# A change to a kernel

A Trainium2 kernel in raw Bass. Each change is traced through the code before it is run; then its result is given, and at the end why.

## The inputs

From the reference program:

~~~python
kernel_name = 'mk_gnn_preln_d2_gnn_r64_6a6c5a'
~~~

The reference program's inputs, by name, type and shape:

~~~text
x: float32 [100000, 48]
src: int32 [25000]
dst: int32 [25000]
edge_attr_40: float32 [25000, 40]
edge_type_8: int32 [25000]
edge_weight: float32 [25000]
edge_weight1: float32 [25000, 1]
node_type_119: int32 [100000]
node_vec: float32 [100000]
L0_gnn_W1: float32 [48, 40]
L0_gnn_b1: float32 [48]
L0_gnn_W2: float32 [48, 48]
L0_gnn_b2: float32 [48]
L0_gnn_emb: float32 [119, 32]
L0_gnn_adaptW: float32 [32, 32]
L0_gnn_gamma: float32 [48]
L0_gnn_beta: float32 [48]
L1_gnn_weight1: float32 [8, 48, 48]
L1_gnn_weight2: float32 [8, 48, 48]
L1_gnn_bias1: float32 [48]
L1_gnn_bias2: float32 [48]
~~~

## The kernel

This version passes the check below. Parts that the changes do not touch are left out, as marked.

~~~python
from contextlib import ExitStack
import concourse.bass as bass
from concourse import mybir
import numpy as np
F32 = mybir.dt.float32
I32 = mybir.dt.int32
ALU = mybir.AluOpType
ACT = mybir.ActivationFunctionType
CONSTS = 13 * 16
AX_X = mybir.AxisListType.X
P = 128
N = 100000
E = 25000
H = 48
RAD = 40
NREL = 8
NTYPE = 119
GEMB = 32
CUTOFF = 6.0
EPS = 1e-5
TILES = 4
BE = TILES * P
NBLOCK = -(-E // BE)
NR = 16
NP = NBLOCK * P * NR
NULL = N
DUMP = NP - 2 * P
assert NULL < DUMP and NP >= N
TW = H + 2
AW = H + 1
G1 = 2 * TILES + NR
G2 = TILES + NR
KW = (G2 + TILES) * H
CW1 = NREL * H
KC = CW1 // P
OFF = -1.0e30
ADDS = 16 * TILES
HALF = 64
SLOTS = 4
ROUNDS = NBLOCK // SLOTS
ZERO_SLOTS = 4
ZERO_ROUNDS = NBLOCK // ZERO_SLOTS
ZERO_1 = ZERO_ROUNDS * 2 // 5
ZERO_2 = ZERO_ROUNDS * 3 // 5
LOOPS = NBLOCK // 2
assert NBLOCK == 2 * LOOPS + 1 == SLOTS * ROUNDS + 1 and CW1 == KC * P
def build(nc, table, edge_idx, edge_rows, edge_feat, dist, norm, rel, w1t, b1, w2b, embt, adaptt,
          gamma, beta, rw1, rb1, rw2, rb2, out):
    agg0 = nc.dram_tensor("agg0", [NP, AW], F32).ap()
    agg1 = nc.dram_tensor("agg1", [NP, H], F32).ap()
    kept = nc.dram_tensor("kept", [NBLOCK, P, KW], F32).ap()
    x_mid = nc.dram_tensor("x_mid", [NBLOCK, P, NR * H], F32).ap()
# ... lines 53 to 56 left out
    with ExitStack() as ctx:
        def sb(name, shape, dt=F32):
            return ctx.enter_context(nc.sbuf_tensor(name, shape, dt))
        def sem(name):
            return ctx.enter_context(nc.semaphore(name))
        def pair_of(make, name, *args):
            return [make(f"{name}_{s}", *args) for s in range(2)]
        def slots_of(make, name, *args):
            return [make(f"{name}_{s}", *args) for s in range(SLOTS)]
        ident = sb("ident", [P, P])
        iota_type = sb("iota_type", [P, NTYPE])
        iota_rel = sb("iota_rel", [P, NREL])
        earlier = sb("earlier", [P, 2 * P])
        dump_id = sb("dump_id", [P, TILES // 2, 2])
        zeros = sb("zeros", [P, NR * AW])
        bias_rows = sb("bias_rows", [P, NR, H])
        half_pi = sb("half_pi", [P, 1])
# ... lines 74 to 78 left out
        adaptt_sb = sb("adaptt_sb", [GEMB, GEMB])
        ada = sb("ada", [GEMB, NTYPE])
        q_sb = sb("q_sb", [NTYPE, NTYPE])
        gamma_b = sb("gamma_b", [P, H])
        beta_b = sb("beta_b", [P, H])
        rb2_b = sb("rb2_b", [P, H])
        rw1_sb = sb("rw1_sb", [H + NREL, CW1])
        rw2_sb = sb("rw2_sb", [P, KC, HALF])
        dist_sb = sb("dist_sb", [P, NBLOCK * TILES])
        cw_a = sb("cw_a", [P, NBLOCK * TILES])
        cw_b = sb("cw_b", [P, NBLOCK * TILES])
        cw_all = sb("cw_all", [P, NBLOCK * TILES])
        idx = pair_of(sb, "idx", [P, 2 * TILES], I32)
        rows = pair_of(sb, "rows", [P, BE], I32)
        feat = pair_of(sb, "feat", [RAD, BE])
        nodes = pair_of(sb, "nodes", [P, G1, TW])
        once = pair_of(sb, "once", [P, TILES], I32)
        kept_out = pair_of(sb, "kept_out", [P, G2 + TILES, H])
        sums = pair_of(sb, "sums", [P, TILES, AW])
        stats = sb("stats", [P, G1, 6])
        mean2 = sb("mean2", [P, G1])
# ... lines 100 to 110 left out
        same_a = pair_of(sb, "same_a", [P, 2, P])
        same_b = pair_of(sb, "same_b", [P, 2, 2 * P])
# ... lines 113 to 126 left out
        msg = sb("msg", [P, TILES, AW])
# ... lines 128 to 151 left out
        ysq = sb("ysq", [P, G2, H])
        yvar = sb("yvar", [P, G2])
        ystd = sb("ystd", [P, G2])
        yrstd = sb("yrstd", [P, G2])
        ynrm = sb("ynrm", [P, G2, H])
        ygam = sb("ygam", [P, G2, H])
        h2 = sb("h2", [P, TILES, H + NREL])
        h2n = sb("h2n", [P, TILES, H])
        h2_t = sb("h2_t", [H + NREL, BE])
        hid1 = sb("hid1", [P, KC, BE])
        msg1_t = sb("msg1_t", [P, BE // 2])
        msg1 = pair_of(sb, "msg1", [P, TILES, H])
        agg_last = slots_of(sb, "agg_last", [P, NR * H])
        x_beta = pair_of(sb, "x_beta", [P, NR, H])
        x_last = slots_of(sb, "x_last", [P, NR * H])
        out_sb = slots_of(sb, "out_sb", [P, NR * H])
        def psum(name, shape):
            return ctx.enter_context(nc.psum_tensor(name, shape, F32))
        ps_t = psum("ps_t", [P, 512])
        ps_q = psum("ps_q", [P, 512])
        ps_h = psum("ps_h", [P, 512])
        ps_m = psum("ps_m", [P, 512])
        ps_s = psum("ps_s", [P, 512])
        ps_k = [psum(f"ps_k{k}", [P, 512]) for k in range(KC)]
        consts_in = sem("consts_in")
        rw1_in = sem("rw1_in")
        rb1_in = sem("rb1_in")
        agg0_set = [sem(f"agg0_set_{k}") for k in range(ZERO_SLOTS)]
        agg1_set = sem("agg1_set")
        idx_in = pair_of(sem, "idx_in")
# ... lines 182 to 197 left out
        S = {n: sem(n) for n in names1 + names2}
# ... lines 199 to 211 left out
        pool_set = sem("pool_set")
# ... lines 213 to 218 left out
        pe_steps = sem("pe_steps")
        def hold(eng, steps, semaphore, value):
            eng.wait_ge(semaphore, value)
            eng.sem_inc(steps, 1)
        def ready(b):
            return b + 3
        def free1(b):
            return b + 2
        def free2(b):
            return b + 1
        def run(eng, block_body):
            with eng.Fori(0, ROUNDS) as i:
                for s in range(SLOTS):
                    block_body(i, s)
            block_body(ROUNDS, 0)
        def skewed(eng, turn):
            turn(0, 0, True, False, False, False)
            turn(0, 1, True, True, False, False)
            turn(1, 0, True, True, True, False)
            turn(1, 1, True, True, True, True)
            with eng.Fori(2, LOOPS) as i:
                turn(i, 0, True, True, True, True)
                turn(i, 1, True, True, True, True)
            turn(LOOPS, 0, True, True, True, True)
            turn(LOOPS, 1, False, True, True, True)
            turn(LOOPS + 1, 0, False, False, True, True)
            turn(LOOPS + 1, 1, False, False, False, True)
        def place(t):
            return (t % 2) * 2 + t // 2
        ps_hidden = [ps_h, ps_k[1]]
        def gate_rows(t):
            return (ps_m, ps_k[0])[t // 2][:, t % 2 * H:(t % 2 + 1) * H]
        blk = ctx.enter_context(nc.Block())
        @blk.sync
        def _(sp):
            def bc(a, n):
                return a.rearrange("(o n) -> o n", o=1).to_broadcast([P, n])
            def flat(a):
                return a.rearrange("o p w -> (o p) w")
            def zero_chunk(r, k, again):
                if again:
                    hold(sp, sp_steps, agg0_set[k], r * 16)
                sp.dma_start(flat(agg0_chunks[bass.ds(r * ZERO_SLOTS + k, 1)]), zeros[:, :]).then_inc(agg0_set[k], 16)
            def zero_rounds(first, last):
                with sp.Fori(first, last) as r:
                    for k in range(ZERO_SLOTS):
                        zero_chunk(r, k, True)
            def stage1_early(i, s):
                b = i * 2 + s
                hold(sp, sp_steps, S["h1_done"], free2(b))
                sp.dma_start(feat[s][:, :], edge_feat[bass.ds(b, 1)].rearrange("o f e -> (o f) e")).then_inc(feat_in[s], 16)
                hold(sp, sp_steps, S["stats_done"], free2(b))
                hold(sp, sp_steps, S["same_done"], free2(b))
                hold(sp, sp_steps, S["once_done"], free2(b))
                sp.dma_start(idx[s][:, :], flat(edge_idx[bass.ds(b, 1)])).then_inc(idx_in[s], 16)
                sp.dma_start(rows[s][:, :], edge_rows[bass.ds(b, 1), BE:2 * BE].to_broadcast([P, BE])).then_inc(rows_in[s], 16)
            def stage1_late(i, s):
                b = i * 2 + s
                hold(sp, sp_steps, S["msg_done"], free2(b))
                hold(sp, sp_steps, S["hid_done"], free2(b))
                sp.dma_start(nodes[s][:, 2 * TILES:G1, :].rearrange("p r w -> p (r w)"),
                             flat(table_chunks[bass.ds(b, 1)])).then_inc(chunk_in[s], 16)
            def stage1_store(i, s):
                b = i * 2 + s
                sp.dma_start(flat(agg1_chunks[bass.ds(b, 1)]), bias_rows[:, :, :].rearrange("p r w -> p (r w)")).then_inc(agg1_set, 16)
                hold(sp, sp_steps, S["kept_done"], ready(b))
                sp.dma_start(flat(kept[bass.ds(b, 1)]), kept_out[s][:, :, :].rearrange("p r w -> p (r w)")).then_inc(kept_stored[s], 16)
            for s in range(2):
                stage1_early(0, s)
                stage1_late(0, s)
            sp.wait_ge(pool_set, 1)
            for k in range(ZERO_SLOTS):
                zero_chunk(0, k, False)
# ... lines 292 to 294 left out
            sp.dma_start(w1t_sb[:, :], w1t).then_inc(consts_in, 16)
            for h in (0, HALF):
                sp.dma_start(b1_sb[h:h + H, :], b1.rearrange("(n o) -> n o", o=1)).then_inc(consts_in, 16)
                sp.dma_start(w2b_sb[h:h + H + 1, :], w2b).then_inc(consts_in, 16)
            sp.dma_start(gamma_b[:, :], bc(gamma, H)).then_inc(consts_in, 16)
            sp.dma_start(beta_b[:, :], bc(beta, H)).then_inc(consts_in, 16)
            sp.dma_start(rb2_b[:, :], bc(rb2, H)).then_inc(consts_in, 16)
            sp.dma_start(norm_all[:, :], norm).then_inc(consts_in, 16)
            sp.dma_start(rel_all[:, :], rel).then_inc(consts_in, 16)
            zero_rounds(1, ZERO_1)
            stage1_early(1, 0)
            zero_rounds(ZERO_1, ZERO_2)
            stage1_late(1, 0)
            stage1_early(1, 1)
            zero_rounds(ZERO_2, ZERO_ROUNDS)
            for k in range(NBLOCK - ZERO_ROUNDS * ZERO_SLOTS):
                zero_chunk(ZERO_ROUNDS, k, True)
            sp.wait_ge(pool_set, 12)
            sp.dma_start(rw1_sb[0:H, :], rw1).then_inc(rw1_in, 16)
            sp.dma_start(rw2_sb[:, :, 0:H], rw2.rearrange("(k p) h -> p k h", p=P)).then_inc(rw1_in, 16)
            for r in range(NREL):
                sp.dma_start(rw1_sb[H + r:H + r + 1, r * H:(r + 1) * H], rb1.rearrange("(o n) -> o n", o=1)).then_inc(rb1_in, 16)
            sp.wait_ge(vec_set, 3)
            stage1_store(0, 0)
            stage1_late(1, 1)
            with sp.Fori(2, LOOPS) as i:
                stage1_early(i, 0)
                stage1_store(i - 2, 1)
# ... lines 323 to 336 left out
            def stage2_idx(i, s):
                b = i * 2 + s
                hold(sp, sp_steps, S["tot_done"], free2(b))
                sp.dma_start(idx[s][:, :], flat(edge_idx[bass.ds(b, 1)])).then_inc(idx2_in[s], 16)
            def stage2_rows(i, s):
                b = i * 2 + s
                hold(sp, sp_steps, S["same1_done"], free2(b))
                hold(sp, sp_steps, S["once1_done"], free2(b))
                sp.dma_start(rows[s][:, :], edge_rows[bass.ds(b, 1), 0:BE].to_broadcast([P, BE])).then_inc(rows2_in[s], 16)
                sp.dma_start(dkey[s][:, :], flat(edge_idx[bass.ds(b, 1), :, 0:TILES])).then_inc(rows2_in[s], 16)
            def stage2_chunk(i, s, first):
                b = i * 2 + s
                hold(sp, sp_steps, S["x2_done"], free2(b))
                if not first:
                    hold(sp, sp_steps, x_stored[s], i * 16)
                sp.dma_start(agg_in[s][:, TILES:G2, :].rearrange("p r w -> p (r w)"),
                             flat(agg0_chunks[bass.ds(b, 1)])).then_inc(agg_chunk_in[s], 16)
                sp.dma_start(kept_in[s][:, :, :].rearrange("p r w -> p (r w)"), flat(kept[bass.ds(b, 1)])).then_inc(kept_got[s], 16)
                sp.dma_start(chunk_x[s][:, :, :].rearrange("p r w -> p (r w)"), flat(table_chunks[bass.ds(b, 1)])).then_inc(kept_got[s], 16)
            def stage2_store(i, s):
                b = i * 2 + s
                hold(sp, sp_steps, S["x2_done"], ready(b))
                sp.dma_start(flat(x_mid[bass.ds(b, 1)]), x2[s][:, TILES:G2, :].rearrange("p r w -> p (r w)")).then_inc(x_stored[s], 16)
# ... lines 360 to 380 left out
            def stage3_loads(i, s, first):
                b = i * SLOTS + s
                if not first:
                    hold(sp, sp_steps, out_done, b - SLOTS + 3)
                    hold(sp, sp_steps, out_stored[s], i * 16)
                sp.dma_start(agg_last[s][:, :], flat(agg1_chunks[bass.ds(b, 1)])).then_inc(last_in[s], 16)
                sp.dma_start(x_last[s][:, :], flat(x_mid[bass.ds(b, 1)])).then_inc(last_in[s], 16)
            for s in range(SLOTS):
                stage3_loads(0, s, True)
            with sp.Fori(1, ROUNDS) as i:
                for s in range(SLOTS):
                    stage3_loads(i, s, False)
            stage3_loads(ROUNDS, 0, False)
            for s in range(SLOTS):
                sp.wait_ge(out_stored[s], 16 * (ROUNDS + (s == 0)))
        @blk.gpsimd
        def _(pool):
            nc.gpsimd.memset(zeros[:, :], 0.0).then_inc(pool_set, 1)
            nc.gpsimd.memset(ident[:, :], 0.0).then_inc(pool_set, 1)
            nc.gpsimd.memset(earlier[:, :], 1.0).then_inc(pool_set, 1)
            nc.gpsimd.memset(rw1_sb[:, :], OFF).then_inc(pool_set, 1)
            nc.gpsimd.memset(gate_in[0][:, :], 1.0).then_inc(pool_set, 1)
            nc.gpsimd.memset(gate_in[1][:, :], 1.0).then_inc(pool_set, 1)
            nc.gpsimd.memset(rw2_sb[:, :, :], 0.0).then_inc(pool_set, 1)
            nc.gpsimd.memset(half_pi[:, :], float(np.pi / 2)).then_inc(pool_set, 1)
            nc.gpsimd.memset(eps[:, :], EPS).then_inc(pool_set, 1)
            nc.gpsimd.iota(iota_type[:, :], pattern=[[1, NTYPE]], base=0, channel_multiplier=0,
                           allow_small_or_imprecise_dtypes=True).then_inc(pool_set, 1)
            nc.gpsimd.iota(iota_rel[:, :], pattern=[[1, NREL]], base=0, channel_multiplier=0,
                           allow_small_or_imprecise_dtypes=True).then_inc(pool_set, 1)
            nc.gpsimd.iota(dump_id[:, :, :], pattern=[[0, TILES // 2], [P, 2]], base=DUMP, channel_multiplier=1,
                           allow_small_or_imprecise_dtypes=True).then_inc(pool_set, 1)
            pool.wait_ge(pool_set, 12)
            nc.gpsimd.affine_select(out=ident[:, :], in_=ident[:, :], compare_op=ALU.not_equal, fill=1.0, base=0,
                                    pattern=[[-1, P]], channel_multiplier=1).then_inc(pool_set, 1)
            nc.gpsimd.affine_select(out=earlier[:, P:2 * P], in_=earlier[:, P:2 * P], compare_op=ALU.is_gt, fill=0.0,
                                    base=0, pattern=[[-1, P]], channel_multiplier=1).then_inc(pool_set, 1)
            pool.sem_inc(adds0_done, 2)
            pool.sem_inc(adds1_done, 2)
            def was_added0(i, s):
                hold(pool, adds0_done, added0[s], (i + 1) * ADDS)
            def was_added1(i, s):
                hold(pool, adds1_done, added1[s], (i + 1) * ADDS)
            def gather_ends(i, s, half):
                b = i * 2 + s
                if half == 0:
                    hold(pool, pool_steps, idx_in[s], (i + 1) * 16)
                    hold(pool, pool_steps, S["hid_ends_done"], free2(b))
                    hold(pool, pool_steps, S["zdst_done"], free2(b))
                else:
                    hold(pool, pool_steps, S["msg_done"], free2(b))
                for t in range((1 - half) * TILES, (2 - half) * TILES):
                    pool.indirect_dma_start(nodes[s][:, t, :], None, table,
                                            bass.IndirectOffsetOnAxis(ap=idx[s][:, t:t + 1], axis=0)).then_inc(ends_in[s], 16)
            def add0(i, s, q):
                b = i * 2 + s
                if q == 0:
                    hold(pool, pool_steps, S["once_done"], ready(b))
                    hold(pool, pool_steps, S["sums_copied"], ready(b))
                else:
                    hold(pool, pool_steps, added0[s], i * ADDS + 32 * q)
                for t in (2 * q, 2 * q + 1):
                    pool.indirect_dma_start(agg0, bass.IndirectOffsetOnAxis(ap=once[s][:, t:t + 1], axis=0),
                                            sums[s][:, t, :], None, compute_op=ALU.add).then_inc(added0[s], 16)
# ... lines 445 to 450 left out
            for k in range(ZERO_SLOTS):
                pool.wait_ge(agg0_set[k], 16 * (ZERO_ROUNDS + (k < NBLOCK - ZERO_ROUNDS * ZERO_SLOTS)))
            add0(0, 0, 0)
            add0(0, 0, 1)
            def adds_and_gathers(i, more):
                was_added0(i - 1, 0)
                add0(i - 1, 1, 0)
                gather_ends(i, 1, 1)
                add0(i - 1, 1, 1)
                gather_ends(i + 1, 0, 0)
                was_added0(i - 1, 1)
                add0(i, 0, 0)
                gather_ends(i + 1, 0, 1)
                add0(i, 0, 1)
                if more:
                    gather_ends(i + 1, 1, 0)
# ... lines 467 to 474 left out
            add0(LOOPS, 0, 1)
            pool.wait_ge(added0[0], ADDS * (LOOPS + 1))
            def gather_agg0(i, s):
                b = i * 2 + s
                hold(pool, pool_steps, idx2_in[s], (i + 1) * 16)
                hold(pool, pool_steps, S["ydiv_done"], free2(b))
                for t in range(TILES):
                    pool.indirect_dma_start(agg_in[s][:, t, :], None, agg0,
                                            bass.IndirectOffsetOnAxis(ap=idx[s][:, TILES + t:TILES + t + 1], axis=0)).then_inc(agg_ends_in[s], 16)
            def add1(i, s):
                b = i * 2 + s
                hold(pool, pool_steps, S["once1_done"], ready(b))
                hold(pool, pool_steps, S["sums1_copied"], ready(b))
                for q in range(TILES // 2):
                    if q:
                        hold(pool, pool_steps, added1[s], i * ADDS + 32 * q)
                    for t in (2 * q, 2 * q + 1):
                        pool.indirect_dma_start(agg1, bass.IndirectOffsetOnAxis(ap=once1[s][:, t:t + 1], axis=0),
                                                sums1[s][:, t, :], None, compute_op=ALU.add).then_inc(added1[s], 16)
            for i, s in ((0, 0), (0, 1), (1, 0), (1, 1), (2, 0)):
                gather_agg0(i, s)
            pool.wait_ge(agg1_set, 16 * NBLOCK)
            gather_agg0(2, 1)
            add1(0, 0)
# ... lines 499 to 510 left out
            for i, s in ((LOOPS - 2, 1), (LOOPS - 1, 0), (LOOPS - 1, 1), (LOOPS, 0)):
                was_added1(*((i, 0) if s else (i - 1, 1)))
                add1(i, s)
            pool.wait_ge(added1[0], ADDS * (LOOPS + 1))
        @blk.tensor
        def _(pe):
            for n in ("onehot_t_done", "q_done", "h1_done", "gate_done", "sums_done",
                      "h2t_done", "k0_done", "k1_done", "k2_done", "m1_done", "m1t_done", "sums1_done"):
                pe.sem_inc(S[n], 2)
            pe.wait_ge(consts_in, CONSTS)
            nc.tensor.matmul(ps_t[0:GEMB, 0:NTYPE], adaptt_sb[:, :], embt_sb[:, :], start=True, stop=True).then_inc(pe_set, 1)
            pe.wait_ge(vec_set, 1)
            nc.tensor.matmul(ps_q[0:NTYPE, 0:NTYPE], embt_sb[:, :], ada[:, :], start=True, stop=True).then_inc(pe_set, 1)
            pe.wait_ge(pool_set, 14)
            pe.wait_ge(vec_set, 2)
            def h1(i, s):
                b = i * 2 + s
                hold(pe, pe_steps, feat_in[s], (i + 1) * 16)
                hold(pe, pe_steps, S["gate_in_done"], free2(b))
                for h in range(2):
                    last = nc.tensor.matmul(ps_hidden[s][HALF * h:HALF * h + H, 0:BE // 2], w1t_sb[:, :],
                                            feat[s][:, h * (BE // 2):(h + 1) * (BE // 2)], start=True, stop=True)
                last.then_inc(S["h1_done"], 1)
            def sums_of_pairs(s, width, m, at):
                for q in range(TILES // 2):
                    a = 2 * q
                    nc.tensor.matmul(ps_s[:, a * width:(a + 1) * width], same_a[s][:, q, :], m[:, at(a), :], start=True, stop=False)
                    nc.tensor.matmul(ps_s[:, a * width:(a + 1) * width], same_b[s][:, q, 0:P], m[:, at(a + 1), :], start=False, stop=True)
                    last = nc.tensor.matmul(ps_s[:, (a + 1) * width:(a + 2) * width], same_b[s][:, q, P:2 * P], m[:, at(a + 1), :],
                                            start=True, stop=True)
                return last
            def stage1(i, s):
                b = i * 2 + s
                hold(pe, pe_steps, S["onehot_done"], ready(b))
                hold(pe, pe_steps, S["onehot_copied"], free1(b))
                for t in range(TILES):
                    last = nc.tensor.transpose(ps_t[0:NTYPE, t * P:(t + 1) * P], onehot[:, t, :], ident[:, :])
                last.then_inc(S["onehot_t_done"], 1)
                hold(pe, pe_steps, S["onehot_copied"], ready(b))
                hold(pe, pe_steps, S["logit_done"], free1(b))
                for t in range(TILES):
                    last = nc.tensor.matmul(ps_q[:, t * NTYPE:(t + 1) * NTYPE], onehot_t[:, t, :], q_sb[:, :], start=True, stop=True)
                last.then_inc(S["q_done"], 1)
                hold(pe, pe_steps, S["gate_in_done"], ready(b))
                hold(pe, pe_steps, S["msg_done"], free1(b))
                for t in range(TILES):
                    h = HALF * (t // 2)
                    last = nc.tensor.matmul(gate_rows(t), gate_in[s][h:h + H + 1, t % 2 * P:(t % 2 + 1) * P],
                                            w2b_sb[h:h + H + 1, :], start=True, stop=True)
                last.then_inc(S["gate_done"], 1)
                hold(pe, pe_steps, S["same_done"], ready(b))
                hold(pe, pe_steps, S["msg_done"], ready(b))
                hold(pe, pe_steps, S["sums_copied"], free1(b))
                sums_of_pairs(s, AW, msg, lambda t: t).then_inc(S["sums_done"], 1)
            h1(0, 0)
            h1(0, 1)
            with pe.Fori(0, LOOPS - 1) as i:
                stage1(i, 0)
                stage1(i, 1)
                h1(i + 1, 0)
                h1(i + 1, 1)
            stage1(LOOPS - 1, 0)
            stage1(LOOPS - 1, 1)
            h1(LOOPS, 0)
            stage1(LOOPS, 0)
            pe.wait_ge(rw1_in, 32)
            pe.wait_ge(rb1_in, 16 * NREL)
            def stage2(i, s, y, e, d, f):
                b = i * 2 + s
                if e:
                    hold(pe, pe_steps, S["rel_done"], ready(b - 1))
                    hold(pe, pe_steps, S["h2_done"], ready(b - 1))
                    hold(pe, pe_steps, S["h2t_copied"], free1(b - 1))
                    for t in range(TILES):
                        last = nc.tensor.transpose(ps_t[0:H + NREL, t * P:(t + 1) * P], h2[:, t, :], ident[:, :])
                    last.then_inc(S["h2t_done"], 1)
                if d:
                    hold(pe, pe_steps, S["m1_copied"], ready(b - 2))
                    hold(pe, pe_steps, S["msg1_done"], free1(b - 2))
                    for t in range(TILES // 2):
                        last = nc.tensor.transpose(ps_q[:, t * P:(t + 1) * P], msg1_t[:, t * P:(t + 1) * P], ident[:, :])
                    last.then_inc(S["m1t_done"], 1)
                if f:
                    hold(pe, pe_steps, S["same1_done"], ready(b - 3))
                    hold(pe, pe_steps, S["msg1_done"], ready(b - 3))
                    hold(pe, pe_steps, S["sums1_copied"], free1(b - 3))
                    sums_of_pairs(1 - s, H, msg1[1 - s], place).then_inc(S["sums1_done"], 1)
                if e:
                    hold(pe, pe_steps, S["h2t_copied"], ready(b - 1))
                    for k in range(KC):
                        hold(pe, pe_steps, S[f"relu{k}_done"], free1(b - 1))
                        nc.tensor.matmul(ps_k[k][:, :], rw1_sb[:, k * P:(k + 1) * P], h2_t[:, :],
                                         start=True, stop=True).then_inc(S[f"k{k}_done"], 1)
                if e:
                    hold(pe, pe_steps, S["m1_copied"], free1(b - 1))
                    for k in range(KC):
                        hold(pe, pe_steps, S[f"relu{k}_done"], ready(b - 1))
                        for h in range(2):
                            last = nc.tensor.matmul(ps_m[HALF * h:HALF * (h + 1), 0:BE // 2], rw2_sb[:, k, :],
                                                    hid1[:, k, h * (BE // 2):(h + 1) * (BE // 2)], start=(k == 0), stop=(k == KC - 1))
                    last.then_inc(S["m1_done"], 1)
            skewed(pe, stage2)
        @blk.scalar
        def _(act):
            for n in ("onehot_copied", "gate_in_done", "std_done", "hid_ends_done", "hid_done", "sums_copied", "ysq_done",
                      "ystd_done", "esq_done", "estd_done", "h2_done", "h2t_copied", "relu0_done", "relu1_done",
                      "relu2_done", "m1_copied", "sums1_copied"):
                act.sem_inc(S[n], 2)
            act.wait_ge(pool_set, 12)
            act.wait_ge(vec_set, 4)
            nc.scalar.activation(cw_b[:, :], cw_a[:, :], ACT.Sin, bias=half_pi[:, :], scale=-float(np.pi) / CUTOFF).then_inc(act_set, 1)
            def gate_hidden(i, s):
                b = i * 2 + s
                hold(act, act_steps, S["h1_done"], ready(b))
                hold(act, act_steps, S["gate_done"], free2(b))
                for h in (0, HALF):
                    last = nc.scalar.activation(gate_in[s][h:h + H, :], ps_hidden[s][h:h + H, 0:BE // 2], ACT.Silu,
                                                bias=b1_sb[h:h + H, :], scale=1.0)
                last.then_inc(S["gate_in_done"], 1)
            def turned_and_std(i, s):
                b = i * 2 + s
                hold(act, act_steps, S["onehot_t_done"], ready(b))
                hold(act, act_steps, S["q_done"], free1(b))
                nc.scalar.copy(onehot_t[:, :, :].rearrange("p t e -> p (t e)"), ps_t[0:NTYPE, :]).then_inc(S["onehot_copied"], 1)
                hold(act, act_steps, S["var_done"], ready(b))
                hold(act, act_steps, S["rstd_done"], free1(b))
                nc.scalar.activation(std[:, :], var[:, :], ACT.Sqrt, bias=eps[:, :], scale=1.0 / H).then_inc(S["std_done"], 1)
            def hidden_and_sums(i, s):
# ... lines 639 to 641 left out
                for r in range(G2):
# ... lines 643 to 647 left out
                    if r == G2 - 1 - TILES:
                        hold(act, act_steps, adds0_done, free2(b))
                        hold(act, act_steps, S["sums_done"], ready(b))
                        nc.scalar.copy(sums[s][:, :, :].rearrange("p t w -> p (t w)"), ps_s[:, 0:TILES * AW]).then_inc(S["sums_copied"], 1)
                row.then_inc(S["hid_done"], 1)
            act.wait_ge(consts_in, CONSTS)
# ... lines 654 to 663 left out
            def stage2(i, s, y, e, d, f):
                b = i * 2 + s
                if e:
                    hold(act, act_steps, S["ecen_done"], ready(b - 1))
                    hold(act, act_steps, S["evar_done"], free1(b - 1))
                    nc.scalar.activation(sq[:, :, :], cen[:, :, :], ACT.Square).then_inc(S["esq_done"], 1)
                if y:
                    hold(act, act_steps, S["ycen_done"], ready(b))
                    hold(act, act_steps, S["yvar_done"], free1(b))
                    nc.scalar.activation(ysq[:, :, :], ycen2[:, :, :], ACT.Square).then_inc(S["ysq_done"], 1)
                if d:
                    hold(act, act_steps, S[f"k{KC - 1}_done"], ready(b - 2))
                    nc.scalar.activation(hid1[:, KC - 1, :], ps_k[KC - 1][:, :], ACT.Relu).then_inc(S[f"relu{KC - 1}_done"], 1)
                if e:
                    hold(act, act_steps, S["evar_done"], ready(b - 1))
                    hold(act, act_steps, S["erstd_done"], free1(b - 1))
                    nc.scalar.activation(estd[:, :], evar[:, :], ACT.Sqrt, bias=eps[:, :], scale=1.0 / H).then_inc(S["estd_done"], 1)
                if y:
                    hold(act, act_steps, S["yvar_done"], ready(b))
                    hold(act, act_steps, S["yrstd_done"], free1(b))
                    nc.scalar.activation(ystd[:, :], yvar[:, :], ACT.Sqrt, bias=eps[:, :], scale=1.0 / H).then_inc(S["ystd_done"], 1)
                if d:
                    hold(act, act_steps, S["m1_done"], ready(b - 2))
                    hold(act, act_steps, S["m1t_done"], free1(b - 2))
                    nc.scalar.copy(msg1_t[:, :], ps_m[:, 0:BE // 2]).then_inc(S["m1_copied"], 1)
                if e:
                    hold(act, act_steps, S["enrm_done"], ready(b - 1))
                    hold(act, act_steps, S["h2t_done"], free1(b - 1))
                    nc.scalar.activation(h2[:, :, 0:H], h2n[:, :, :], ACT.Relu).then_inc(S["h2_done"], 1)
                    hold(act, act_steps, S["h2t_done"], ready(b - 1))
                    hold(act, act_steps, S["k2_done"], free1(b - 1))
                    nc.scalar.copy(h2_t[:, :], ps_t[0:H + NREL, :]).then_inc(S["h2t_copied"], 1)
                if f:
                    hold(act, act_steps, adds1_done, free2(b - 3))
                    hold(act, act_steps, S["sums1_done"], ready(b - 3))
                    nc.scalar.copy(sums1[1 - s][:, :, :].rearrange("p t w -> p (t w)"), ps_s[:, 0:TILES * H]).then_inc(S["sums1_copied"], 1)
                if e:
                    hold(act, act_steps, S["m1_done"], free1(b - 1))
                    for k in range(KC - 1):
                        hold(act, act_steps, S[f"k{k}_done"], ready(b - 1))
                        nc.scalar.activation(hid1[:, k, :], ps_k[k][:, :], ACT.Relu).then_inc(S[f"relu{k}_done"], 1)
            skewed(act, stage2)
            def stage3(i, s):
                b = i * SLOTS + s
                hold(act, act_steps, out_done, ready(b))
                act.dma_start(out_chunks[bass.ds(b, 1)].rearrange("o p w -> (o p) w"), out_sb[s][:, :]).then_inc(out_stored[s], 16)
            run(act, stage3)
        @blk.vector
        def _(dve):
# ... lines 713 to 720 left out
            V = nc.vector
            def cols(a, n):
                return a.unsqueeze(2).to_broadcast([P, a.shape[1], n])
            def each(a, n):
                return a.unsqueeze(1).to_broadcast([P, n, a.shape[1]])
            dve.wait_ge(consts_in, CONSTS)
            dve.wait_ge(pe_set, 1)
            V.tensor_copy(ada[:, :], ps_t[0:GEMB, 0:NTYPE]).then_inc(vec_set, 1)
            dve.wait_ge(pe_set, 2)
            V.tensor_copy(q_sb[:, :], ps_q[0:NTYPE, 0:NTYPE]).then_inc(vec_set, 1)
# ... lines 731 to 733 left out
            dve.wait_ge(act_set, 2)
            V.tensor_tensor(cw_a[:, :], cw_all[:, :], cw_b[:, :], ALU.max).then_inc(vec_set, 1)
            dve.wait_ge(act_set, 3)
            V.tensor_scalar(cw_a[:, :], cw_b[:, :], 1.0, 0.5, ALU.add, ALU.mult).then_inc(act_set, 1)
            dve.wait_ge(act_set, 4)
            V.scalar_tensor_tensor(out=cw_all[:, :], in0=dist_sb[:, :], scalar=CUTOFF, in1=cw_a[:, :],
                                   op0=ALU.is_lt, op1=ALU.mult).then_inc(act_set, 1)
            dve.wait_ge(act_set, 5)
            dve.wait_ge(pool_set, 14)
            def same_node(s, keys):
                for q in range(TILES // 2):
                    a = 2 * q
                    V.tensor_scalar(same_a[s][:, q, :], rows[s][:, a * P:(a + 1) * P], keys[:, a:a + 1], None, ALU.is_equal)
                    last = V.tensor_scalar(same_b[s][:, q, :], rows[s][:, a * P:(a + 2) * P],
                                           keys[:, a + 1:a + 2], None, ALU.is_equal)
                return last
            def count_ahead(s, keys, work, counts):
                for t in range(TILES):
                    a = t - t % 2
                    n = P * (1 + t % 2)
                    last = V.scalar_tensor_tensor(out=work[:, t, 0:n], in0=rows[s][:, a * P:a * P + n], scalar=keys[:, t:t + 1],
                                                  in1=earlier[:, 2 * P - n:2 * P], op0=ALU.is_equal, op1=ALU.mult,
                                                  accum_out=counts[:, t:t + 1])
                return last
            dump = dump_id[:, :, :].rearrange("p q a -> p (q a)")
            def keep_hidden(i, s):
                b = i * 2 + s
                dve.wait_ge(S["hid_done"], ready(b))
                V.tensor_scalar(hmean[:, :], hsum[s][:, :], -1.0 / H, None, ALU.mult).then_inc(S["hmean_done"], 1)
                dve.wait_ge(S["hmean_done"], ready(b))
                V.tensor_tensor(kept_out[s][:, 0:G2, :], hid[s][:, :, :], cols(hmean[:, :], H), ALU.add).then_inc(S["kept_done"], 1)
            def stage1(i, s, behind, first):
# ... lines 766 to 768 left out
                dve.wait_ge(chunk_in[s], (i + 1) * 16)
                dve.wait_ge(S["onehot_t_done"], free1(b))
                V.tensor_tensor(onehot[:, :, :], each(iota_type[:, :], TILES),
                                nodes[s][:, TILES:2 * TILES, H + 1:H + 2].bitcast(I32).to_broadcast([P, TILES, NTYPE]),
# ... lines 773 to 777 left out
                def of(n):
                    return stats[:, :, n:n + 1].rearrange("p r o -> p (r o)")
# ... lines 780 to 834 left out
                V.tensor_scalar(mmean[:, :], msum[:, :], -1.0 / H, None, ALU.mult).then_inc(S["mmean_done"], 1)
                dve.wait_ge(S["sums_done"], free1(b))
                V.tensor_copy(msg[:, :, H:AW], nodes[s][:, 0:TILES, H:H + 1])
                dve.wait_ge(S["mmean_done"], ready(b))
                V.tensor_tensor(msg[:, :, 0:H], msg_raw[:, :, :], cols(mmean[:, :], H), ALU.add).then_inc(S["msg_done"], 1)
            stage1(0, 0, False, True)
            stage1(0, 1, True, True)
# ... lines 842 to 846 left out
            def stage2(i, s, y, e, d, f):
                b = i * 2 + s
                if y:
                    dve.wait_ge(agg_chunk_in[s], (i + 1) * 16)
                    dve.wait_ge(agg_ends_in[s], (i + 1) * (TILES * 16))
                    V.tensor_scalar(tot[:, :], agg_in[s][:, :, H:AW].rearrange("p r o -> p (r o)"), 1e-8, None, ALU.max).then_inc(S["tot_done"], 1)
                if e:
                    dve.wait_ge(S["x2_done"], ready(b - 1))
# ... lines 855 to 864 left out
                if e:
                    dve.wait_ge(S["emean_done"], ready(b - 1))
                    V.tensor_tensor(cen[:, :, :], x2[1 - s][:, 0:TILES, :], cols(nmean[:, :], H), ALU.add).then_inc(S["ecen_done"], 1)
                    dve.wait_ge(S["h2t_done"], free1(b - 1))
                    V.tensor_tensor(h2[:, :, H:H + NREL], each(iota_rel[:, :], TILES),
                                    rel_all[:, bass.ds((b - 1) * TILES, TILES)].unsqueeze(2).to_broadcast([P, TILES, NREL]),
# ... lines 871 to 878 left out
                if d:
                    dve.wait_ge(rows2_in[s], i * 32)
                    V.tensor_tensor(turn1[:, :], dump, dkey[s][:, :], ALU.subtract).then_inc(S["turn1_done"], 1)
                    dve.wait_ge(S["sums1_done"], free2(b - 2))
                    same_node(s, dkey[s]).then_inc(S["same1_done"], 1)
                if y:
# ... lines 885 to 904 left out
                if d:
# ... lines 906 to 908 left out
                    dve.wait_ge(S["m1t_done"], ready(b - 2))
                    dve.wait_ge(S["sums1_done"], free2(b - 2))
                    V.tensor_tensor(msg1[s][:, :, :], ps_q[:, 0:2 * P].rearrange("p (t h) -> p t h", t=TILES)[:, :, 0:H],
                                    cols(norm_all[:, bass.ds((b - 2) * TILES, TILES)], H), ALU.mult).then_inc(S["msg1_done"], 1)
# ... lines 913 to 919 left out
            def stage3(i, s):
                b = i * SLOTS + s
                dve.wait_ge(last_in[s], (i + 1) * 32)
                V.tensor_tensor(x_beta[s % 2][:, :, :], x_last[s][:, :].rearrange("p (r h) -> p r h", r=NR), each(beta_b[:, :], NR),
                                ALU.add).then_inc(x_beta_done, 1)
                dve.wait_ge(x_beta_done, ready(b))
                V.scalar_tensor_tensor(out=out_sb[s][:, :], in0=agg_last[s][:, :], scalar=0.0,
                                       in1=x_beta[s % 2][:, :, :].rearrange("p r h -> p (r h)"),
                                       op0=ALU.max, op1=ALU.add).then_inc(out_done, 1)
            run(dve, stage3)
def kernel(**inputs):
# ... lines 931 to 933 left out
    ep = NBLOCK * BE
    def edges(v, fill=0):
        full = np.full((ep,), fill, v.dtype)
        full[:E] = v.reshape(-1)
        return full.reshape(NBLOCK, TILES, P)
    def columns(v):
        return v.transpose(0, 2, 1)
    src, dst = edges(a["src"], NULL), edges(a["dst"], NULL)
    table = np.zeros((NP, TW), np.float32)
    table[:N, :H] = a["x"]
# ... lines 944 to 947 left out
    arrays = {
        "table": table,
        "edge_idx": np.concatenate([columns(dst), columns(src)], 2),
        "edge_rows": np.concatenate([dst.reshape(NBLOCK, BE), src.reshape(NBLOCK, BE)], 1),
        "edge_feat": feat.reshape(NBLOCK, BE, RAD).transpose(0, 2, 1),
        "dist": columns(edges(a["edge_weight"])).transpose(1, 0, 2).reshape(P, NBLOCK * TILES),
        "norm": columns(edges(a["edge_weight1"]))[:, :, [0, 2, 1, 3]].transpose(1, 0, 2).reshape(P, NBLOCK * TILES),
        "rel": columns(edges(a["edge_type_8"])).transpose(1, 0, 2).reshape(P, NBLOCK * TILES),
        "w1t": a["L0_gnn_W1"].T,
        "b1": a["L0_gnn_b1"],
        "w2b": np.concatenate([a["L0_gnn_W2"].T, a["L0_gnn_b2"][None]], 0),
        "embt": a["L0_gnn_emb"].T,
        "adaptt": a["L0_gnn_adaptW"].T,
        "gamma": a["L0_gnn_gamma"],
        "beta": a["L0_gnn_beta"],
        "rw1": a["L1_gnn_weight1"].transpose(1, 0, 2).reshape(H, CW1),
        "rb1": a["L1_gnn_bias1"],
        "rw2": a["L1_gnn_weight2"].reshape(CW1, H),
        "rb2": a["L1_gnn_bias2"],
    }
    nc = bacc.Bacc("TRN2", target_bir_lowering=False, num_devices=1)
    given, aps = {}, []
    for name, v in arrays.items():
        v = np.ascontiguousarray(v)
        given[f"in_{name}"] = v
        aps.append(nc.dram_tensor(f"in_{name}", v.shape, mybir.dt.from_np(v.dtype), kind="ExternalInput").ap())
    out = nc.dram_tensor("out_0", (NP, H), F32, kind="ExternalOutput").ap()
# ... lines 975 to 978 left out
~~~

## The check

Each version is built for the chip and then run in the instruction-level simulator with its race detector on. The run must end, and the outputs must be finite and agree with the reference within bounds. A version can fail by a data race, a semaphore race, a deadlock, NaN or inf, wrong values, a read of memory that it has not written, or a refusal by the build. The simulator fills memory that was never written with NaN and refuses most reads of bytes that still belong to an earlier tile.

## Change 1, to the kernel above

~~~diff
--- before.py
+++ after.py
@@ -82,7 +82,7 @@
         gamma_b = sb("gamma_b", [P, H])
         beta_b = sb("beta_b", [P, H])
         rb2_b = sb("rb2_b", [P, H])
-        rw1_sb = sb("rw1_sb", [H + NREL, CW1])
+        rw1_sb = sb("rw1_sb", [P, CW1])
         rw2_sb = sb("rw2_sb", [P, KC, HALF])
         dist_sb = sb("dist_sb", [P, NBLOCK * TILES])
         cw_a = sb("cw_a", [P, NBLOCK * TILES])
@@ -155,10 +155,10 @@
         yrstd = sb("yrstd", [P, G2])
         ynrm = sb("ynrm", [P, G2, H])
         ygam = sb("ygam", [P, G2, H])
-        h2 = sb("h2", [P, TILES, H + NREL])
+        h2 = sb("h2", [P, TILES, HALF])
         h2n = sb("h2n", [P, TILES, H])
-        h2_t = sb("h2_t", [H + NREL, BE])
-        hid1 = sb("hid1", [P, KC, BE])
+        h2_t = sb("h2_t", [P, BE // 2])
+        hid1 = sb("hid1", [P, KC, 2, BE // 2])
         msg1_t = sb("msg1_t", [P, BE // 2])
         msg1 = pair_of(sb, "msg1", [P, TILES, H])
         agg_last = slots_of(sb, "agg_last", [P, NR * H])
@@ -169,10 +169,10 @@
             return ctx.enter_context(nc.psum_tensor(name, shape, F32))
         ps_t = psum("ps_t", [P, 512])
         ps_q = psum("ps_q", [P, 512])
-        ps_h = psum("ps_h", [P, 512])
         ps_m = psum("ps_m", [P, 512])
         ps_s = psum("ps_s", [P, 512])
-        ps_k = [psum(f"ps_k{k}", [P, 512]) for k in range(KC)]
+        ps_k01 = psum("ps_k01", [P, 2, 512])
+        ps_k2 = psum("ps_k2", [P, 2, 512])
         consts_in = sem("consts_in")
         rw1_in = sem("rw1_in")
         rb1_in = sem("rb1_in")
@@ -243,11 +243,11 @@
             turn(LOOPS, 1, False, True, True, True)
             turn(LOOPS + 1, 0, False, False, True, True)
             turn(LOOPS + 1, 1, False, False, False, True)
-        def place(t):
-            return (t % 2) * 2 + t // 2
-        ps_hidden = [ps_h, ps_k[1]]
+        def chunk_rows(k):
+            return (ps_k01, ps_k2)[k // 2][:, :, k % 2 * (BE // 2):(k % 2 + 1) * (BE // 2)]
+        ps_hidden = [ps_k2[:, 0, :], ps_k01[:, 1, :]]
         def gate_rows(t):
-            return (ps_m, ps_k[0])[t // 2][:, t % 2 * H:(t % 2 + 1) * H]
+            return (ps_m[:, :], ps_k01[:, 0, :])[t // 2][:, t % 2 * H:(t % 2 + 1) * H]
         blk = ctx.enter_context(nc.Block())
         @blk.sync
         def _(sp):
@@ -309,11 +309,13 @@
             zero_rounds(ZERO_2, ZERO_ROUNDS)
             for k in range(NBLOCK - ZERO_ROUNDS * ZERO_SLOTS):
                 zero_chunk(ZERO_ROUNDS, k, True)
-            sp.wait_ge(pool_set, 12)
-            sp.dma_start(rw1_sb[0:H, :], rw1).then_inc(rw1_in, 16)
+            sp.wait_ge(pool_set, 13)
+            for h in (0, HALF):
+                sp.dma_start(rw1_sb[h:h + H, :], rw1).then_inc(rw1_in, 16)
             sp.dma_start(rw2_sb[:, :, 0:H], rw2.rearrange("(k p) h -> p k h", p=P)).then_inc(rw1_in, 16)
             for r in range(NREL):
-                sp.dma_start(rw1_sb[H + r:H + r + 1, r * H:(r + 1) * H], rb1.rearrange("(o n) -> o n", o=1)).then_inc(rb1_in, 16)
+                for h in (0, HALF):
+                    sp.dma_start(rw1_sb[h + H + r:h + H + r + 1, r * H:(r + 1) * H], rb1.rearrange("(o n) -> o n", o=1)).then_inc(rb1_in, 16)
             sp.wait_ge(vec_set, 3)
             stage1_store(0, 0)
             stage1_late(1, 1)
@@ -399,6 +401,7 @@
             nc.gpsimd.memset(ident[:, :], 0.0).then_inc(pool_set, 1)
             nc.gpsimd.memset(earlier[:, :], 1.0).then_inc(pool_set, 1)
             nc.gpsimd.memset(rw1_sb[:, :], OFF).then_inc(pool_set, 1)
+            nc.gpsimd.memset(h2[:, :, :], 0.0).then_inc(pool_set, 1)
             nc.gpsimd.memset(gate_in[0][:, :], 1.0).then_inc(pool_set, 1)
             nc.gpsimd.memset(gate_in[1][:, :], 1.0).then_inc(pool_set, 1)
             nc.gpsimd.memset(rw2_sb[:, :, :], 0.0).then_inc(pool_set, 1)
@@ -410,7 +413,7 @@
                            allow_small_or_imprecise_dtypes=True).then_inc(pool_set, 1)
             nc.gpsimd.iota(dump_id[:, :, :], pattern=[[0, TILES // 2], [P, 2]], base=DUMP, channel_multiplier=1,
                            allow_small_or_imprecise_dtypes=True).then_inc(pool_set, 1)
-            pool.wait_ge(pool_set, 12)
+            pool.wait_ge(pool_set, 13)
             nc.gpsimd.affine_select(out=ident[:, :], in_=ident[:, :], compare_op=ALU.not_equal, fill=1.0, base=0,
                                     pattern=[[-1, P]], channel_multiplier=1).then_inc(pool_set, 1)
             nc.gpsimd.affine_select(out=earlier[:, P:2 * P], in_=earlier[:, P:2 * P], compare_op=ALU.is_gt, fill=0.0,
@@ -521,7 +524,7 @@
             nc.tensor.matmul(ps_t[0:GEMB, 0:NTYPE], adaptt_sb[:, :], embt_sb[:, :], start=True, stop=True).then_inc(pe_set, 1)
             pe.wait_ge(vec_set, 1)
             nc.tensor.matmul(ps_q[0:NTYPE, 0:NTYPE], embt_sb[:, :], ada[:, :], start=True, stop=True).then_inc(pe_set, 1)
-            pe.wait_ge(pool_set, 14)
+            pe.wait_ge(pool_set, 15)
             pe.wait_ge(vec_set, 2)
             def h1(i, s):
                 b = i * 2 + s
@@ -531,12 +534,12 @@
                     last = nc.tensor.matmul(ps_hidden[s][HALF * h:HALF * h + H, 0:BE // 2], w1t_sb[:, :],
                                             feat[s][:, h * (BE // 2):(h + 1) * (BE // 2)], start=True, stop=True)
                 last.then_inc(S["h1_done"], 1)
-            def sums_of_pairs(s, width, m, at):
+            def sums_of_pairs(s, width, m):
                 for q in range(TILES // 2):
                     a = 2 * q
-                    nc.tensor.matmul(ps_s[:, a * width:(a + 1) * width], same_a[s][:, q, :], m[:, at(a), :], start=True, stop=False)
-                    nc.tensor.matmul(ps_s[:, a * width:(a + 1) * width], same_b[s][:, q, 0:P], m[:, at(a + 1), :], start=False, stop=True)
-                    last = nc.tensor.matmul(ps_s[:, (a + 1) * width:(a + 2) * width], same_b[s][:, q, P:2 * P], m[:, at(a + 1), :],
+                    nc.tensor.matmul(ps_s[:, a * width:(a + 1) * width], same_a[s][:, q, :], m[:, a, :], start=True, stop=False)
+                    nc.tensor.matmul(ps_s[:, a * width:(a + 1) * width], same_b[s][:, q, 0:P], m[:, a + 1, :], start=False, stop=True)
+                    last = nc.tensor.matmul(ps_s[:, (a + 1) * width:(a + 2) * width], same_b[s][:, q, P:2 * P], m[:, a + 1, :],
                                             start=True, stop=True)
                 return last
             def stage1(i, s):
@@ -561,7 +564,7 @@
                 hold(pe, pe_steps, S["same_done"], ready(b))
                 hold(pe, pe_steps, S["msg_done"], ready(b))
                 hold(pe, pe_steps, S["sums_copied"], free1(b))
-                sums_of_pairs(s, AW, msg, lambda t: t).then_inc(S["sums_done"], 1)
+                sums_of_pairs(s, AW, msg).then_inc(S["sums_done"], 1)
             h1(0, 0)
             h1(0, 1)
             with pe.Fori(0, LOOPS - 1) as i:
@@ -573,16 +576,16 @@
             stage1(LOOPS - 1, 1)
             h1(LOOPS, 0)
             stage1(LOOPS, 0)
-            pe.wait_ge(rw1_in, 32)
-            pe.wait_ge(rb1_in, 16 * NREL)
+            pe.wait_ge(rw1_in, 3 * 16)
+            pe.wait_ge(rb1_in, 2 * 16 * NREL)
             def stage2(i, s, y, e, d, f):
                 b = i * 2 + s
                 if e:
                     hold(pe, pe_steps, S["rel_done"], ready(b - 1))
                     hold(pe, pe_steps, S["h2_done"], ready(b - 1))
                     hold(pe, pe_steps, S["h2t_copied"], free1(b - 1))
-                    for t in range(TILES):
-                        last = nc.tensor.transpose(ps_t[0:H + NREL, t * P:(t + 1) * P], h2[:, t, :], ident[:, :])
+                    for q in range(TILES // 2):
+                        last = nc.tensor.transpose(ps_t[:, q * P:(q + 1) * P], h2[:, 2 * q:2 * q + 2, :].rearrange("p t w -> p (t w)"), ident[:, :])
                     last.then_inc(S["h2t_done"], 1)
                 if d:
                     hold(pe, pe_steps, S["m1_copied"], ready(b - 2))
@@ -594,20 +597,22 @@
                     hold(pe, pe_steps, S["same1_done"], ready(b - 3))
                     hold(pe, pe_steps, S["msg1_done"], ready(b - 3))
                     hold(pe, pe_steps, S["sums1_copied"], free1(b - 3))
-                    sums_of_pairs(1 - s, H, msg1[1 - s], place).then_inc(S["sums1_done"], 1)
+                    sums_of_pairs(1 - s, H, msg1[1 - s]).then_inc(S["sums1_done"], 1)
                 if e:
                     hold(pe, pe_steps, S["h2t_copied"], ready(b - 1))
                     for k in range(KC):
                         hold(pe, pe_steps, S[f"relu{k}_done"], free1(b - 1))
-                        nc.tensor.matmul(ps_k[k][:, :], rw1_sb[:, k * P:(k + 1) * P], h2_t[:, :],
-                                         start=True, stop=True).then_inc(S[f"k{k}_done"], 1)
+                        for h in range(2):
+                            last = nc.tensor.matmul(chunk_rows(k)[:, h, :], rw1_sb[HALF * h:HALF * h + H + NREL, k * P:(k + 1) * P],
+                                                    h2_t[HALF * h:HALF * h + H + NREL, :], start=True, stop=True)
+                        last.then_inc(S[f"k{k}_done"], 1)
                 if e:
                     hold(pe, pe_steps, S["m1_copied"], free1(b - 1))
                     for k in range(KC):
                         hold(pe, pe_steps, S[f"relu{k}_done"], ready(b - 1))
                         for h in range(2):
                             last = nc.tensor.matmul(ps_m[HALF * h:HALF * (h + 1), 0:BE // 2], rw2_sb[:, k, :],
-                                                    hid1[:, k, h * (BE // 2):(h + 1) * (BE // 2)], start=(k == 0), stop=(k == KC - 1))
+                                                    hid1[:, k, h, :], start=(k == 0), stop=(k == KC - 1))
                     last.then_inc(S["m1_done"], 1)
             skewed(pe, stage2)
         @blk.scalar
@@ -616,7 +621,7 @@
                       "ystd_done", "esq_done", "estd_done", "h2_done", "h2t_copied", "relu0_done", "relu1_done",
                       "relu2_done", "m1_copied", "sums1_copied"):
                 act.sem_inc(S[n], 2)
-            act.wait_ge(pool_set, 12)
+            act.wait_ge(pool_set, 13)
             act.wait_ge(vec_set, 4)
             nc.scalar.activation(cw_b[:, :], cw_a[:, :], ACT.Sin, bias=half_pi[:, :], scale=-float(np.pi) / CUTOFF).then_inc(act_set, 1)
             def gate_hidden(i, s):
@@ -673,7 +678,7 @@
                     nc.scalar.activation(ysq[:, :, :], ycen2[:, :, :], ACT.Square).then_inc(S["ysq_done"], 1)
                 if d:
                     hold(act, act_steps, S[f"k{KC - 1}_done"], ready(b - 2))
-                    nc.scalar.activation(hid1[:, KC - 1, :], ps_k[KC - 1][:, :], ACT.Relu).then_inc(S[f"relu{KC - 1}_done"], 1)
+                    nc.scalar.activation(hid1[:, KC - 1, :, :], chunk_rows(KC - 1), ACT.Relu).then_inc(S[f"relu{KC - 1}_done"], 1)
                 if e:
                     hold(act, act_steps, S["evar_done"], ready(b - 1))
                     hold(act, act_steps, S["erstd_done"], free1(b - 1))
@@ -692,7 +697,7 @@
                     nc.scalar.activation(h2[:, :, 0:H], h2n[:, :, :], ACT.Relu).then_inc(S["h2_done"], 1)
                     hold(act, act_steps, S["h2t_done"], ready(b - 1))
                     hold(act, act_steps, S["k2_done"], free1(b - 1))
-                    nc.scalar.copy(h2_t[:, :], ps_t[0:H + NREL, :]).then_inc(S["h2t_copied"], 1)
+                    nc.scalar.copy(h2_t[:, :], ps_t[:, 0:BE // 2]).then_inc(S["h2t_copied"], 1)
                 if f:
                     hold(act, act_steps, adds1_done, free2(b - 3))
                     hold(act, act_steps, S["sums1_done"], ready(b - 3))
@@ -701,7 +706,7 @@
                     hold(act, act_steps, S["m1_done"], free1(b - 1))
                     for k in range(KC - 1):
                         hold(act, act_steps, S[f"k{k}_done"], ready(b - 1))
-                        nc.scalar.activation(hid1[:, k, :], ps_k[k][:, :], ACT.Relu).then_inc(S[f"relu{k}_done"], 1)
+                        nc.scalar.activation(hid1[:, k, :, :], chunk_rows(k), ACT.Relu).then_inc(S[f"relu{k}_done"], 1)
             skewed(act, stage2)
             def stage3(i, s):
                 b = i * SLOTS + s
@@ -739,7 +744,7 @@
             V.scalar_tensor_tensor(out=cw_all[:, :], in0=dist_sb[:, :], scalar=CUTOFF, in1=cw_a[:, :],
                                    op0=ALU.is_lt, op1=ALU.mult).then_inc(act_set, 1)
             dve.wait_ge(act_set, 5)
-            dve.wait_ge(pool_set, 14)
+            dve.wait_ge(pool_set, 15)
             def same_node(s, keys):
                 for q in range(TILES // 2):
                     a = 2 * q
@@ -951,7 +956,7 @@
         "edge_rows": np.concatenate([dst.reshape(NBLOCK, BE), src.reshape(NBLOCK, BE)], 1),
         "edge_feat": feat.reshape(NBLOCK, BE, RAD).transpose(0, 2, 1),
         "dist": columns(edges(a["edge_weight"])).transpose(1, 0, 2).reshape(P, NBLOCK * TILES),
-        "norm": columns(edges(a["edge_weight1"]))[:, :, [0, 2, 1, 3]].transpose(1, 0, 2).reshape(P, NBLOCK * TILES),
+        "norm": columns(edges(a["edge_weight1"])).transpose(1, 0, 2).reshape(P, NBLOCK * TILES),
         "rel": columns(edges(a["edge_type_8"])).transpose(1, 0, 2).reshape(P, NBLOCK * TILES),
         "w1t": a["L0_gnn_W1"].T,
         "b1": a["L0_gnn_b1"],
~~~

### Trace

1. The hunks in order.
- `rw1_sb` grows from 56 to 128 partitions.
- `h2` becomes `[P, TILES, 64]`, `h2_t` `[P, 256]`, `hid1` `[P, KC, 2, 256]`.
- PSUM: `ps_h` and the three `ps_k` banks go; `ps_k01` and `ps_k2` come, each `[P, 2, 512]`.
- `place` goes; `chunk_rows(k)` comes; `ps_hidden` and `gate_rows` are remapped.
- SP: `pool_set` 13, two `rw1` loads, 16 `rb1` loads.
- Pool: a memset of `h2`; later `pool_set` waits become 13 or 15.
- PE: `sums_of_pairs` loses `at`; waits 48 and 256; two transposes; two half matmuls per chunk; a new `hid1` index.
- ACT: relu over `chunk_rows(k)`; `h2_t` copied from `ps_t[:, 0:256]`.
- Host: `norm` loses its permutation.

2. Space. In SBUF, `rw1_sb` keeps 1536 B per partition, `h2` goes from 896 to 1024, `h2_t` from 2048 to 1024, and `hid1` stays at 6144. The net is a drop of 896 B. PSUM was 8 banks (`ps_t, ps_q, ps_h, ps_m, ps_s`, three `ps_k`) and is now 4 + 2 + 2 = 8. It fits exactly.

3. `pool_set`. Memsets are zeros, ident, earlier, rw1, h2, two gate_in, rw2, half_pi and eps, which is 10; three iotas make 13; two selects make 15. SP waits 13 before loading `rw1_sb` and `rw2_sb`, ACT waits 13 before any `h2` write, and PE and DVE wait 15. The printed `pool_set, 1` wait still means `zeros`, the first memset. The counts agree.

4. `h2` padding. Is a column read unwritten? ACT writes 0:48, DVE writes 48:56, and the memset gives 56:64 its zeros, which nothing overwrites. The transpose reads all 128 columns of a tile pair, every one of them written.

5. Weight copies. For h = 0 and 64, rows h:h+48 hold `rw1`, and rows h+48+r hold `rb1` in relation r's columns with OFF elsewhere. The topmost used row is 64+48+7 = 119. Signals: three loads on `rw1_in` give 48; 8 × 2 loads on `rb1_in` give 256. PE waits exactly these, so all loads have landed.

6. Layout. Transpose q puts `h2[p, 2q+h, f]` at `ps_t[64h+f, 128q+p]`. ACT copies columns 0:256, all written by q = 0 and 1. The half matmul takes rows 64h to 64h+55, K = 56 on both operands, so half h, column 128q+p is edge tile 2q+h. The product lands in `hid1[:, k, h, :]`, then `ps_m[64h:64h+64, 0:256]`, then `msg1_t`. The second transpose gives `ps_q[p, 128q+64h+f]`, whose view with t=4 has index 2q+h, the edge tile itself. Previously half h held tiles 2h+q, hence `place` and the `[0, 2, 1, 3]` of `norm`. Both removals match: for t=1, q=0 and h=1 now give tile 1.

7. Operand legality. Stationary and moving operands start together at partition 0 or 64. An output `chunk_rows(k)[:, h, :]` is 256 fp32, 1 KiB inside one bank. ACT's input spans two banks as a 3-D pattern over `[P, 2, 256]`, and the Trainium skill states that one instruction may read several PSUM banks on trn2.

8. Do the two row tiles share a bank? Half h goes to bank h of `ps_k01` or `ps_k2`. Row tile 0 always writes bank 0 and row tile 64 always bank 1, for k = 0, 1 and 2. Different row tiles never meet in a bank here. The increment sits on the h=1 matmul; matmuls finish in program order, so it covers h=0 as well.

9. Stage 1 remap. `ps_hidden[0]` is bank 0 of `ps_k2`, `ps_hidden[1]` bank 1 of `ps_k01`; gate rows for t = 0, 1 use `ps_m`, for t = 2, 3 bank 0 of `ps_k01`. These are four distinct banks, as before.

10. Do chunks 0 and 1 now share banks between PE and ACT? `chunk_rows(0)` is `ps_k01[:, :, 0:256]`; `chunk_rows(1)` is `ps_k01[:, :, 256:512]`. Both occupy bank 0 and bank 1 of `ps_k01`, on all 128 partitions. Formerly they were `ps_k[0]` and `ps_k[1]`, separate banks.

11. Order for block 0, at b=1. PE holds `relu0_done` at `free1(0)` = 2, met by the initial 2, runs chunk 0 and raises `k0_done` to 3. It then holds `relu1_done` at 2, also met initially, and starts chunk 1 into the same two banks. ACT holds `m1_done` at 2 (met) and `k0_done` at `ready(0)` = 3, then reads `chunk_rows(0)`. Nothing makes PE's chunk 1 wait for `relu0_done` at 3: its only wait is on `relu1_done`, from the previous block. Nothing makes ACT's read wait for `k1_done` either, since that hold comes after it.

12. A middle block c: chunk 1 needs `relu1_done` at c+2, which is the previous block's relu; relu 0 needs `k0_done` at c+3. The pair is unordered again. The last block has the same lines.

13. Does timing keep them apart? ACT is released by the increment that also frees PE to go straight on to chunk 1. ACT might arrive late because of `sums1` work ahead of it in its queue, but in block 0 the f part is absent. Overlap is likely. The bytes are disjoint (columns 0:256 against 256:512), so this is no byte overlap; it is a bank conflict. The Trainium skill says a TensorE write and a ScalarE read on one bank and quadrant at once raise a collision even at disjoint columns, and that readers get wrong data.

14. The reverse pair: does relu 1 overlap the next block's chunk 0? PE's second matmul loop holds `relu1_done` and `relu2_done` at `ready(b - 1)` before the next turn, so the next chunk 0 follows all three relus. Chunk 2 is alone in `ps_k2`, so relu 1 while chunk 2 runs touches other banks.

15. Does `start=True` of chunk 1 damage chunk 0? It clears written-bits over the bank, not data, and chunk 0 is a finished single matmul. No value is lost that way.

16. `h2_t` reuse: ACT holds `k2_done` at `free1(b - 1)` before rewriting, and k2 is the last reader of the previous block. Closed.

17. Weighing. Layout, counts, padding and space all hold. The sole fault is steps 10 to 13: PE writes chunk 1 in the two banks from which ACT reads chunk 0, with no semaphore between. The forecast is a PSUM bank conflict in the first stage-2 block. What remains uncertain is whether the detector judges by bank, since the bytes themselves do not overlap.

Verdict before the run: it fails with a data race (chance of passing: 36 in 100).

### Result

The version failed with a data race.

~~~text
PsumBankConflict: PSUM bank conflict (core 0): Activation READ(ps_k01) and the earlier PE WRITE(ps_k01) both use PSUM bank 4, partitions 0-31, and nothing orders them: the earlier instruction is PE instruction #987 and engine Activation is only synchronized with PE instructions through #986.
Prior Instruction I-1761 :  PE Matmult out=[dt.float32@ps_k01_set+256:[[1024, 128], [1, 256]]] in=[dt.float32@h2_t_set:[[256, 56], [1, 256]], dt.float32@rw1_sb_set+128:[[384, 56], [1, 128]]] start_tensor_calc=True stop_tensor_calc=True tile_size=(64, 128) tile_position=(0, 0) 
Current Instruction I-2367 : ACT Activation out=[dt.float32@hid1_set:[[1536, 128], [1, 512]]] in=[dt.float32@ps_k01_set:[[1024, 128], [512, 2], [1, 256]], 0, 1, 0] func=ActivationFunctionType.Relu  update:S[relu0_done]++1
~~~

## Trying a fix

Step 11 found it. PE #987 is chunk 1's h=0 matmul (`ps_k01+256`, `rw1_sb+128`), I-1761; #986 is chunk 0's last. ACT's I-2367 is relu 0, reading bank 4. ACT must wait for chunk 1 before reading the shared pair; that keeps PE's matmuls free of a new wait.

~~~diff
--- before.py
+++ after.py
@@ -705,4 +705,5 @@
                 if e:
                     hold(act, act_steps, S["m1_done"], free1(b - 1))
+                    hold(act, act_steps, S[f"k{KC - 2}_done"], ready(b - 1))
                     for k in range(KC - 1):
                         hold(act, act_steps, S[f"k{k}_done"], ready(b - 1))
~~~

Relu 0 and relu 1 now follow both writers of `ps_k01`; chunk 2 writes only `ps_k2`, and the next chunk 0 follows relu 1 through the `m1` loop. No cycle arises: chunk 1 needs only the previous block's `relu1_done`. The next `k1_done` increment follows relu 1, so the added wait races with nothing. The remaining risk is a fault in the new layout that this stop hid, though its index arithmetic holds. Chance of passing: 88 in 100.

The patched version passed the check.

The patched version passed, which confirms that the unordered pair was the fault and that the new layout's values agree. It was not run on a chip. The added hold cures the fault by ordering relu 0 after chunk 1. It gives up the overlap of these two and keeps the whole change. The loop's own `k1_done` hold is now redundant. Counting PE's instructions up to #987 shows that the first stage-2 block, block 0, failed first. A hold in PE on `relu0_done` at `ready(b - 1)` before chunk 1 would order the same pair the other way round; it was not run.

## Why change 1 failed

Before the change, `ps_k[0]` and `ps_k[1]` kept the two chunks in separate banks, and that separation was the protection. The rule goes by bank and quadrant, not by bytes; it stands in the message and in the Trainium skill. A chip can be harmed: the skill reports that such an overlap raises `PSUM_COLLISION` and mostly corrupts the read, disjoint columns included. Not run on a chip here.

The trace in hindsight. Steps 10 and 11 decided it. Step 11's "Nothing makes ACT's read wait for `k1_done` either" also holds, and the patched version supplies exactly that wait.

One clause of step 13 is loose: PE never waits on `k0_done`, so that increment does not free it for chunk 1; as step 11 says, chunk 1 waits only on `relu1_done`. Recounted: `pool_set` 10 + 3 + 2 = 15; `rw1_in` 3 × 16 = 48; `rb1_in` 2 × 16 × 8 = 256; SBUF +128 - 1024 = -896 B; 8 banks.

Step 13's "Overlap is likely" is a guess about timing, and the verdict does not need it. Step 17's doubt is settled: the detector judges by bank. Step 6 rests partly on unprinted lines of stage 2; the patched version keeps that layout and its values agree.

To carry over. When a change packs outputs that had separate PSUM banks into shared ones, check that any two accesses by different engines to the same bank and 32-partition quadrant are ordered, reads against reads included, even where the columns are disjoint. Accesses to different quadrants of one bank may overlap.
